# A change to a kernel

A Trainium2 kernel in raw Bass. Each change is traced through the code before it is run; then its result is given, and at the end why.

## The inputs

From the reference program:

~~~python
kernel_name = 'mk_sandwich_d1_jaxref_r8_1482c4'
_drawn_inputs = setup_inputs
def setup_inputs(seed: int=0):
    np.random.seed(seed)
    _w = jnp.asarray
    def _L0_attn_setup():
        import jax, jax.numpy as jnp
        import numpy as np
        B, N, E = (2, 256, 256)
        H, D = (16, 128)
        BASE = 10000.0
        def rope(t, offset=0):
            d = t.shape[-1]
            pos = jnp.arange(t.shape[1], dtype=jnp.float32) + offset
            inv = BASE ** (-jnp.arange(0, d, 2, dtype=jnp.float32) / d)
            ang = pos[:, None] * inv[None, :]
            cos = jnp.cos(ang)[None, :, None, :]
            sin = jnp.sin(ang)[None, :, None, :]
            t1, t2 = (t[..., :d // 2], t[..., d // 2:])
            return jnp.concatenate([t1 * cos - t2 * sin, t2 * cos + t1 * sin], axis=-1)
        key = jax.random.key(seed)
        ks = jax.random.split(key, 6)
        s = lambda k, shape, fan: jax.random.normal(k, shape, jnp.float32) / np.sqrt(fan)
        return {'x': jax.random.normal(ks[0], (B, N, E), jnp.float32), 'Wq': s(ks[1], (H * D, E), E), 'Wkv': s(ks[2], (2 * D, E), E), 'Wkvh': s(ks[3], (2 * H, E), E), 'Wg': s(ks[4], (2 * H, E), E), 'Wout': s(ks[5], (E, H * D), H * D)}
    _L0_attn_in = _L0_attn_setup()
    def _L0_ffn_setup():
        import jax, jax.numpy as jnp
        import numpy as np
        GROUP_SIZE = 64
        def ternary_quant(w_fp32, g=GROUP_SIZE):
            w = w_fp32.astype(jnp.bfloat16)
            w_g = w.reshape(-1, g)
            scale = jnp.clip(jnp.mean(jnp.abs(w_g), axis=-1, keepdims=True), 1e-08, None)
            q = jnp.clip(jnp.round(w_g / scale), -1, 1)
            w_hat = (q * scale).reshape(w.shape)
            return w + jax.lax.stop_gradient(w_hat - w)
        def rms_norm(x):
            eps = jnp.finfo(x.dtype).eps.astype(jnp.float32)
            xf = x.astype(jnp.float32)
            inv = jax.lax.rsqrt(jnp.mean(xf * xf, axis=-1, keepdims=True) + eps)
            return (xf * inv).astype(x.dtype)
        key = jax.random.key(seed)
        k1, k2, k3 = jax.random.split(key, 3)
        B, S, D = (2, 256, 256)
        H = 4 * D
        x = jax.random.normal(k1, (B, S, D), dtype=jnp.float32).astype(jnp.bfloat16)
        w_gate_up = jax.random.normal(k2, (2 * H, D), dtype=jnp.float32) * 0.02
        w_proj = jax.random.normal(k3, (D, H), dtype=jnp.float32) * 0.02
        return {'x': x, 'w_gate_up': w_gate_up, 'w_proj': w_proj}
    _L0_ffn_in = _L0_ffn_setup()
    _d = {'L0_attn_x': _L0_attn_in['x'], 'L0_attn_Wq': _L0_attn_in['Wq'], 'L0_attn_Wkv': _L0_attn_in['Wkv'], 'L0_attn_Wkvh': _L0_attn_in['Wkvh'], 'L0_attn_Wg': _L0_attn_in['Wg'], 'L0_attn_Wout': _L0_attn_in['Wout'], 'L0_ffn_w_gate_up': _L0_ffn_in['w_gate_up'], 'L0_ffn_w_proj': _L0_ffn_in['w_proj']}
    _x0 = _d['L0_attn_x']
    _d['L0_attn_x'] = jax.random.normal(jax.random.fold_in(jax.random.key(seed), 1), (16, 256, 256), dtype=_x0.dtype)
    del _x0
    return _d
def setup_inputs(seed=0):
    import zlib
    import numpy as np
    out = dict(_drawn_inputs(seed))
    spreads = {}
    factors = {}
    for name, (base, spread) in spreads.items():
        noise = np.random.default_rng([zlib.crc32(name.encode()), seed]).standard_normal(out[name].shape)
        drawn = base * np.exp(spread * noise) if base else spread * noise
        out[name] = jnp.asarray(drawn.astype(out[name].dtype))
    for name, factor in factors.items():
        out[name] = (out[name] * factor).astype(out[name].dtype)
    return out
~~~

## The kernel

This version passes the check below. Parts that the changes do not touch are left out, as marked.

~~~python
from contextlib import ExitStack
import numpy as np
import concourse.bass as bass
from concourse import mybir
F32 = mybir.dt.float32
F32R = mybir.dt.float32r
BF16 = mybir.dt.bfloat16
ACT = mybir.ActivationFunctionType
ALU = mybir.AluOpType
AX = mybir.AxisListType
P = 128
BATCH, N, E = 16, 256, 256
H, D = 16, 128
FF = 4 * E
# ... lines 15 to 22 left out
PAIRS = H // HP
# ... lines 24 to 27 left out
LAG = dict(project=0, cos=0, swap=0, key=0, rope=1, score=1, softmax=2, turn=3, value=4, out=5)
DRAIN = LAG["out"] + 3
VH_STEP = 1
FRONT = dict(turn=0, split=0, split_lo=1, keys=1, gates=2, gates_one=2, key_swap=2, key_cos=3, key_sin=3, key_rope=4,
             decay_a=3, decay_b=4, coef=5, weigh=5, sum=5, store=6, made=5, taken=5, turned=6, values_hi=7, values_lo=7, vh=7)
AHEAD = dict(stats_a=3, stats_b=4, invert=5, norm_a=6, norm_b=7)
FIRST = dict(stats_a=0, stats_b=0, invert=0, norm_a=1, norm_b=1, turn=2, split=2, split_lo=3, keys=3, gates=4,
             gates_one=4, key_swap=4, key_cos=5, key_sin=5, key_rope=6, decay_a=5, decay_b=6, coef=6, weigh=6, sum=6,
# ... lines 36 to 47 left out
ROUND = 2 * PAIRS
ROWS_STEP = 1
KH_LEAD = 2
PLACE_DVE = {PAIRS - 6: 0, PAIRS - 4: 1, PAIRS - 2: 2, PAIRS: 3}
PLACE_POOL = {PAIRS: 4, PAIRS + 1: 5}
def sandwich_kernel(nc, x, wq, wkv, wkvh, wg, wout, wgu, wproj, rope, out):
    ctx = ExitStack()
    with ctx:
# ... lines 56 to 60 left out
        wq_hi = sb("wq_hi", [P, ET, H, D], F32R)
        wq_lo = sb("wq_lo", [P, ET, H, D], F32R)
# ... lines 63 to 66 left out
        wo_hi = sb("wo_hi", [P, H, E], F32R)
        wo_lo = sb("wo_lo", [P, H, E], F32R)
        tables = sb("tables", [P, 4, N])
        ident = sb("ident", [P, P])
# ... lines 71 to 80 left out
        vh_col = [sb(f"vh_col{i}", [P, NT, 2 * H]) for i in range(2)]
# ... lines 82 to 99 left out
        q_rot = [carve(HP, N) for _ in range(2)]
        q_cos = [carve(HP, N) for _ in range(2)]
        q_swap = [carve(HP, N) for _ in range(2)]
        kh_all = [carve(HP, N) for _ in range(4)]
# ... lines 104 to 107 left out
        T = [carve(HP, 3 * P) for _ in range(2)]
        k_head = [carve(HP, N) for _ in range(2)]
# ... lines 110 to 112 left out
        gate_e = carve(N)
# ... lines 114 to 116 left out
        kv_cum = [carve(N) for _ in range(2)]
# ... lines 118 to 120 left out
        w_words = [carve(FF // 2) for _ in range(4)]
        w_bf, w_signs, w_other, w_tern = (a.bitcast(BF16) for a in w_words)
        keys_at = used[0]
        keys = [carve(N) for _ in range(2)][::-1]
# ... lines 125 to 130 left out
        QF = 4
        stage_q0 = spare[:, 0:QF * E].rearrange("p (h e) -> p h e", e=E)
        used[0] = w_stage_at
        stage_q1 = carve(H - QF, E)
# ... lines 135 to 140 left out
        w_final = [carve(FF // 2) for _ in range(CHUNKS)]
# ... lines 142 to 145 left out
        hid = [carve(FT, N) for _ in range(2)]
        x2n = [carve(NT, E) for _ in range(2)]
        assert used[0] <= y_at
        used[0] = T_at
        sig = [carve(FC * N) for _ in range(2)]
        zn = [carve(NT, E) for _ in range(2)]
# ... lines 152 to 183 left out
        kh_dram = nc.dram_tensor("kh_rows", [BATCH, H, N], F32, kind="Internal").ap()
        psum = ctx.enter_context(nc.psum_tensor("psum", [P, 8, 512], F32))
        bank = [psum[:, i, :] for i in range(8)]
        Q_BANK, O_BANK, Y_BANK, F_BANK = bank[0], bank[5], bank[6], bank[7]
        S_BANK, PT_BANK = bank[1:3], bank[3:5]
# ... lines 189 to 195 left out
        w_turned, w_hi_done, w_lo_done = sem("w_turned"), sem("w_hi_done"), sem("w_lo_done")
# ... lines 197 to 199 left out
        kg_ready, k_swapped, k_cos_done, k_sin_done, k_ready = (
            sem(k) for k in ("kg_ready", "k_swapped", "k_cos_done", "k_sin_done", "k_ready"))
        gate_exp, gate_one, decay_done, coef_done, kvw_done, cum_done = (
            sem(k) for k in ("gate_exp", "gate_one", "decay_done", "coef_done", "kvw_done", "cum_done"))
# ... lines 204 to 211 left out
        q_ready, q_swapped, q_cosined, q_sined, q_roped = (
            sem(k) for k in ("q_ready", "q_swapped", "q_cosined", "q_sined", "q_roped"))
# ... lines 214 to 219 left out
        wt_rows, wt_in, wt_stored, wt_back = (sem(f"wt_{k}") for k in ("rows", "in", "stored", "back"))
# ... lines 221 to 265 left out
        def chunks_done(c0, of=1):
# ... lines 267 to 289 left out
            for s in range(FDRAIN):
                step(BATCH, s)
        def x2_rows(u, i):
            return x2n[i] if u else xn
        def place_at(g0, s, where):
            if isinstance(g0, int) and g0 + s >= STEPS - PAIRS:
                return where.get(g0 + s - (STEPS - PAIRS))
        def x_tiles(g0):
            return x_batch(g0, NT * E // PAIRS)
# ... lines 299 to 306 stand in the diff
        turns += [(("q", 2 * i), wq_hi, wq_lo) for i in range(H // 2)]
        turns += [(("o", 2 * i), wo_hi, wo_lo) for i in range(H // 2)]
        turns = [(*a, b, max([i + 1 for i in range(n) if turn_banks[i] == b], default=0))
                 for n, (a, b) in enumerate(zip(turns, turn_banks))]
        def turn_target(what, w):
            if what == "kv":
                return w[:, :, :], lambda b: b.rearrange("p (k c) -> p k c", k=ET)
            if what == "hg":
                return w[:, :, 0:4 * H], lambda b: b[:, 0:ET * 4 * H].rearrange("p (k c) -> p k c", k=ET)
# ... lines 316 to 319 left out
        def is_first(g0, s):
            return isinstance(g0, int) and g0 + s == 0
        def later_turns(g0, s):
            if isinstance(g0, int) and g0 == 0 and s + 1 < len(LATER_STEPS):
                return range(LATER_STEPS[s], LATER_STEPS[s + 1])
            return ()
        @block.sync
        def _(sp):
# ... lines 328 to 331 left out
            sp.dma_start(stage_hg[0:2 * H, :], wkvh).then_inc(w_in["hg"], 16)
            sp.dma_start(stage_hg[2 * H:4 * H, :], wg).then_inc(w_in["hg"], 16)
            q_rows = wq.rearrange("(t p) e -> p t e", p=P)
            sp.dma_start(stage_q0, q_rows[:, 0:QF, :]).then_inc(w_in["q0"], 16)
            sp.dma_start(tables[:, :, :], rope).then_inc(tables_in, 16)
            sp.dma_start(X[:, NT:2 * NT, :], tile_rows[:, NT:2 * NT, :]).then_inc(x_second, 16)
            sp.dma_start(stage_q1, q_rows[:, QF:H, :]).then_inc(w_in["q1"], 16)
# ... lines 339 to 345 left out
            def store_kh(c0, par):
                row = kh_flat[bass.ds(address(c0 * (H * N // PAIRS)), H * N)]
                sp.wait_ge(cum_done, c0 + PAIRS)
                sp.dma_start(row.rearrange("(h n) -> h n", n=N), kv_cum[par][0:H, :]).then_inc(kh_stored, 16)
            def spread_kh(g0, p):
                g = g0 + p
                if isinstance(g, int) and not g < STEPS:
                    return
                row = kh_flat[bass.ds(address(g * (H * N // PAIRS)), HP * N)]
                at_least(sp, k_scaled, g - 3)
                if p % PAIRS == 0:
                    sp.wait_ge(kh_stored, g * (16 // PAIRS) + 16)
                elif is_first(g, -1):
                    sp.wait_ge(kh_stored, 16)
                sp.dma_start(kh_all[p % 4], row.rearrange("(h n) -> h n", n=N).partition_broadcast(P))\
                  .then_inc(kh_in[p % 4], 16)
            def batch(g0, par, steps):
                for s in range(steps):
                    if isinstance(g0, int) and g0 == STEPS - PAIRS and s == 0:
                        sp.wait_ge(wt_in, 16 + 16 * CHUNKS)
                        sp.wait_ge(wt_stored, 16 + 16 * CHUNKS)
                        for c in range(CHUNKS):
                            sp.dma_start(w_final[c], tern_dram[c]).then_inc(wt_back, 16)
# ... lines 369 to 375 stand in the diff
                        if c < CHUNKS - ET:
                            o = o.rearrange("p (t e) -> p t e", e=E)
                        sp.dma_start(o, i_).then_inc(wt_rows, 16)
                    if isinstance(g0, int) and g0 == 0 and s == PAIRS - 1:
                        sp.wait_ge(w_turned, len(turns))
                        sp.dma_start(w_stage.rearrange("p (t e) -> p t e", e=E), gu_rows[0]).then_inc(wt_in, 16)
                        sp.dma_start(X[:, half:TILES, :], tile_rows[:, half:TILES, :]).then_inc(x_rest, 16)
                    c0 = chunk_at(g0, s, "next_load")
                    if c0 is not None:
                        rows = rows_flat[bass.ds(address(c0 * (P * FF // ROUND) + P * FF // 2), P * FF)]
                        sp.wait_ge(wt_rows, 16 * CHUNKS)
                        sp.dma_start(w_stage, rows.rearrange("(p f) -> p f", f=FF)).then_inc(wt_in, 16)
                    c0 = chunk_at(g0, s, "store_chunk")
                    if c0 is not None:
                        rows = tern_flat[bass.ds(address(c0 * (P * FF // 2 // ROUND) - P * FF // 4), P * FF // 2)]
# ... lines 391 to 397 stand in the diff
            out_rows = out.rearrange("b (t p) e -> p (b t) e", p=P)
            with sp.Fori(0, BATCH - 3, 2) as u:
                for i in range(2):
                    rows = out_rows[:, bass.ds(address((u + i) * NT), NT), :]
                    sp.wait_ge(res_done, u + i + 1)
                    sp.dma_start(rows, res[i]).then_inc(stored[i], 16)
            sp.wait_ge(res_done, BATCH - 1)
            sp.dma_start(out_rows[:, TILES - 2 * NT:TILES - NT, :], res[0]).then_inc(stored[0], 16)
# ... lines 406 to 411 left out
        def _(pool):
            nc.gpsimd.memset(minus_half[:, :], -0.5).then_inc(zeroed, 1)
            nc.gpsimd.memset(ident[:, :], 0.0).then_inc(zeroed, 1)
# ... lines 415 to 419 left out
            for m in (ident, ident_bf):
# ... lines 421 to 425 left out
            def invert_x(c0):
# ... lines 427 to 430 left out
                nc.gpsimd.tensor_tensor(ln1_minus, ln1_agg[:, :, 0], minus_one, ALU.mult).then_inc(ln1_neg, PAIRS)
# ... lines 432 to 435 left out
                nc.gpsimd.tensor_tensor(ln1_bias, ln1_minus, ln1_rstd, ALU.mult).then_inc(ln1_biased, PAIRS)
            def key_sin(c0):
                pool.wait_ge(k_swapped, c0 + PAIRS)
                nc.gpsimd.tensor_tensor(k_swap, k_swap, sink, ALU.mult).then_inc(k_sin_done, PAIRS)
            def key_rope(c0, par):
                pool.wait_ge(k_sin_done, c0 + PAIRS)
                pool.wait_ge(k_cos_done, c0 + PAIRS)
                at_least(pool, k_scaled, c0 - PAIRS)
                nc.gpsimd.tensor_tensor(keys[par], k_cos, k_swap, ALU.add).then_inc(k_ready, PAIRS)
            def invert_y(c0):
# ... lines 446 to 448 left out
                nc.gpsimd.tensor_tensor(ln2_minus, ln2_agg[:, :, 0], minus_one, ALU.mult).then_inc(ln2_neg, PAIRS)
# ... lines 450 to 453 left out
                nc.gpsimd.tensor_tensor(ln2_bias, ln2_minus, ln2_rstd, ALU.mult).then_inc(ln2_biased, PAIRS)
# ... lines 455 to 458 left out
            def queries_sin(g0, s):
                at = pair_at(g0, s, LAG["rope"])
                if at:
                    g, p, _ = at
                    swap, spread = q_swap[p % 2], sinq.unsqueeze(1).to_broadcast([P, HP, N])
                    pool.wait_ge(q_swapped, g + 1)
                    nc.gpsimd.tensor_tensor(swap, swap, spread, ALU.mult).then_inc(q_sined, 1)
            def queries_add(g0, s):
                at = pair_at(g0, s, LAG["rope"])
                if at:
                    g, p, _ = at
                    pool.wait_ge(q_sined, g + 1)
                    pool.wait_ge(q_cosined, g + 1)
                    at_least(pool, s_ready, (g - 2) * HP + HP)
                    nc.gpsimd.tensor_tensor(q_rot[p % 2], q_cos[p % 2], q_swap[p % 2], ALU.add).then_inc(q_roped, 1)
            def scale_keys(g0, par, s):
                at = pair_at(g0, s, LAG["key"])
                if at:
                    g, p, _ = at
# ... lines 478 to 481 left out
                    nc.gpsimd.tensor_tensor(k_head[p % 2], keys[par].unsqueeze(1).to_broadcast([P, HP, N]), kh_all[p % 4],
                                            ALU.mult).then_inc(k_scaled, 1)
            def normalise(g0, s):
                at = pair_at(g0, s, LAG["softmax"])
                if at:
                    g, p, _ = at
# ... lines 488 to 490 left out
                    nc.gpsimd.tensor_tensor(tb, tb, r.unsqueeze(3).to_broadcast([P, HP, 3, P]), ALU.mult).then_inc(p_ready, 1)
            def weights_scale(g0, s):
                c0 = chunk_at(g0, s, "scale")
                if c0 is not None:
                    pool.wait_ge(wt_summed, chunks_done(c0))
                    nc.gpsimd.tensor_scalar(w_scale, w_sums, 1.0 / GROUP, 1e-8, ALU.mult, ALU.max).then_inc(wt_scaled, ROUND)
                    nc.gpsimd.tensor_scalar(w_half, w_sums, 0.5 / GROUP, 0.5e-8, ALU.mult, ALU.max)\
                        .then_inc(wt_scaled, ROUND)
                    nc.gpsimd.tensor_scalar(w_below, w_sums, -0.5 / GROUP, -0.5e-8, ALU.mult, ALU.min)\
# ... lines 500 to 505 left out
            def invert_x2(u):
# ... lines 507 to 510 left out
                nc.gpsimd.tensor_tensor(x2_minus, x2_agg[:, :, 0], minus_one, ALU.mult).then_inc(x2_neg, 1)
# ... lines 512 to 515 left out
                nc.gpsimd.tensor_tensor(x2_bias, x2_minus, x2_rstd, ALU.mult).then_inc(x2_biased, 1)
            def invert_z(u, i):
# ... lines 518 to 521 left out
                nc.gpsimd.tensor_tensor(z_minus, z_agg[:, :, 0], minus_one, ALU.mult).then_inc(z_neg, 1)
# ... lines 523 to 526 left out
                nc.gpsimd.tensor_tensor(z_bias, z_minus, z_rstd, ALU.mult).then_inc(z_biased, 1)
# ... lines 528 to 539 left out
            def step(u0, s):
# ... lines 541 to 549 left out
                at = unit_at(u0, s, FLAG["out"])
                if at and not last_unit(at[0]):
                    add_x(*at)
                at = unit_at(u0, s, FLAG["z"])
                if at:
                    invert_z(*at)
                at = unit_at(u0, s, FLAG["up"])
                if at:
                    split_hidden(*at, 2)
# ... lines 559 to 565 stand in the diff
                    scale_keys(g0, par, s)
                    c0 = front_at(g0, s, "invert")
                    if c0 is not None:
                        invert_x(c0)
                    c0 = tail_at(g0, s, "invert")
                    if c0 is not None:
                        invert_y(c0)
                    c0 = front_at(g0, s, "key_sin")
                    if c0 is not None:
                        key_sin(c0)
                    c0 = front_at(g0, s, "key_rope")
                    if c0 is not None:
                        key_rope(c0, 1 - par)
                    c0 = tail_at(g0, s, "add")
                    if c0 is not None:
                        residual(c0)
                    weights_scale(g0, s)
                    place_down(g0, s)
                    if first_unit_at(g0, s, "invert"):
                        invert_x2(0)
                    early_unit_step(g0, s, step)
# ... lines 587 to 595 stand in the diff
        def _(pe):
            def three_passes(o, pairs_hi_lo, start=True, stop=True, skip=False):
                passes = [ab for ah, al, bh, bl in pairs_hi_lo for ab in ((ah, bh), (ah, bl), (al, bh))]
                for i, (a, b) in enumerate(passes):
# ... lines 600 to 605 stand in the diff
                at_least(pe, w_lo_done, left)
                came = ("q0" if what[1] < QF else "q1") if kind == "q" else kind
                pe.wait_ge(w_in[came], 32 if kind == "hg" else 16)
                b = bank[b]
                if kind == "kv":
                    blocks = [(b[:, (k * 2 + t) * P:(k * 2 + t + 1) * P], stage_kv[:, t, k * P:(k + 1) * P])
                              for k in range(ET) for t in range(2)]
                elif kind == "hg":
                    blocks = [(b[:, k * 4 * H:(k + 1) * 4 * H], stage_hg[0:4 * H, k * P:(k + 1) * P]) for k in range(ET)]
                elif kind == "q":
                    stage, first = (stage_q0, what[1]) if what[1] < QF else (stage_q1, what[1] - QF)
                    blocks = [(b[:, (k * 2 + j) * P:(k * 2 + j + 1) * P], stage[:, first + j, k * P:(k + 1) * P])
                              for k in range(ET) for j in range(2)]
                else:
                    blocks = [(b[:, (j * ET + t) * P:(j * ET + t + 1) * P],
                               stage_o[:, t, (what[1] + j) * D:(what[1] + j + 1) * D])
                              for j in range(2) for t in range(ET)]
                for o, i_ in blocks:
                    n = i_.shape[0]
                    last = nc.tensor.transpose(o, i_, ident[0:n, 0:n])
                last.then_inc(w_turned, 1)
            def turn_x(c0, par):
                at_least(pe, vh_copied, c0)
                if c0 == 0:
                    for t in range(NT):
                        pe.wait_ge(ln1_done, (t + 1) * (PAIRS // NT))
                        for k in range(ET):
                            last = nc.tensor.transpose(FIRST_BANK[:, k * N + t * P:k * N + (t + 1) * P],
                                                       xn[:, t, k * P:(k + 1) * P], ident[:, :])
# ... lines 635 to 639 left out
                for k in range(ET):
                    for t in range(NT):
                        last = nc.tensor.transpose(F_BANK[:, k * N + t * P:k * N + (t + 1) * P],
                                                   xn[:, t, k * P:(k + 1) * P], ident[:, :])
                last.then_inc(xt_turned, PAIRS)
            def project_keys(c0, par):
                pe.wait_ge(xt_lo_done, c0 + PAIRS)
                xs = [(xt_hi[par][:, k, :], xt_lo[par][:, k, :]) for k in range(ET)]
                three_passes(F_BANK[:, 0:N], [(wkv_hi[:, k, 0:D], wkv_lo[:, k, 0:D], *xs[k]) for k in range(ET)])
                three_passes(F_BANK[:, N:2 * N], [(whg_hi[:, k, :], whg_lo[:, k, :], *xs[k]) for k in range(ET)])\
                    .then_inc(kg_ready, PAIRS)
            def first_keys():
                halves = ((F_BANK[:, 0:N], wkv_hi, wkv_lo, slice(0, D)), (F_BANK[:, N:2 * N], whg_hi, whg_lo, slice(0, P)))
                pe.wait_ge(w_lo_done, 2)
# ... lines 654 to 660 left out
                for o, hi, _, c in halves:
# ... lines 662 to 665 left out
            def project_values(c0, par):
                if c0 > 0:
                    pe.wait_ge(cum_done, c0 + PAIRS)
                b = F_BANK if c0 else FIRST_BANK
# ... lines 670 to 674 left out
            def make_values(c0, par):
                pe.wait_ge(cum_done, c0 + PAIRS)
                three_passes(F_BANK[:, 0:N], [(wkv_hi[:, k, D:2 * D], wkv_lo[:, k, D:2 * D], xt_hi[par][:, k, :],
                                               xt_lo[par][:, k, :]) for k in range(ET)]).then_inc(v_made, PAIRS)
            def turn_values(c0, par):
                pe.wait_ge(v_taken, c0 - PAIRS)
                for t in range(NT):
                    last = nc.tensor.transpose(F_BANK[:, N + t * 2 * H:N + (t + 1) * 2 * H],
                                               kv_cum[par][0:2 * H, t * P:(t + 1) * P], ident[0:2 * H, 0:2 * H])
                last.then_inc(vh_turned, PAIRS)
                for t in range(NT):
                    last = nc.tensor.transpose(F_BANK[:, t * D:(t + 1) * D], v_flat[:, t * P:(t + 1) * P], ident[:, :])
                last.then_inc(v_ready, PAIRS)
            def turn_vh(c0, par):
                pe.wait_ge(cum_done, c0 + PAIRS)
                pe.wait_ge(v_lo_done, c0 + PAIRS)
                for t in range(NT):
                    last = nc.tensor.transpose(F_BANK[:, t * 2 * H:(t + 1) * 2 * H], kv_cum[par][0:2 * H, t * P:(t + 1) * P],
                                               ident[0:2 * H, 0:2 * H])
                last.then_inc(vh_turned, PAIRS)
            def spread_first():
                pe.wait_ge(cum_done, PAIRS)
                for j in range(HP):
                    last = nc.tensor.matmul(S_BANK[0][:, j * N:(j + 1) * N], ident[0:2 * H, j:j + 1].to_broadcast([2 * H, P]),
                                            kv_cum[0][0:2 * H, :], start=True, stop=True, skip_group_check=True)
                last.then_inc(kh_spread, 1)
            def project(g0, par, s):
                at = pair_at(g0, s, LAG["project"])
                if at:
                    g, p, _ = at
                    if p == 0:
                        pe.wait_ge(xt_lo_done, g0 + PAIRS)
                    if g0 == 0:
                        pe.wait_ge(w_lo_done, 3 + p)
                    at_least(pe, q_swapped, g)
                    for j in range(HP):
                        h = p * HP + j
                        last = three_passes(Q_BANK[:, j * N:(j + 1) * N],
                                            [(wq_hi[:, k, h, :], wq_lo[:, k, h, :], xt_hi[par][:, k, :],
                                              xt_lo[par][:, k, :]) for k in range(ET)])
                    last.then_inc(q_ready, 1)
            def score(g0, par, s):
                at = pair_at(g0, s, LAG["score"])
                if at:
                    g, p, _ = at
# ... lines 720 to 722 left out
                    if is_first(g0, g):
                        pe.wait_ge(v_lo_done, PAIRS)
                    for j in range(HP):
                        sj = S_BANK[j]
# ... lines 727 to 731 left out
            def turn(g0, par, s):
                at = pair_at(g0, s, LAG["turn"])
                if at:
                    g, p, _ = at
                    tb = T[p % 2]
                    if isinstance(g0, int) and g == 0:
                        pe.wait_ge(w_lo_done, max(last_turn[3], last_turn[4]))
                    pe.wait_ge(p_ready, g + 1)
                    for j in range(HP):
                        b = PT_BANK[j]
                        at_least(pe, pt_lo_done, head_count(g - 1, j))
                        nc.tensor.transpose(b[:, 0:P], tb[:, j, 2 * P:3 * P], ident[:, :])
                        nc.tensor.transpose(b[:, P:2 * P], tb[:, j, 0:P], ident[:, :])
                        nc.tensor.transpose(b[:, 2 * P:3 * P], tb[:, j, P:2 * P], ident[:, :]).then_inc(pt_ready, 1)
            def value(g0, par, s):
                at = pair_at(g0, s, LAG["value"])
                if at:
# ... lines 749 to 753 left out
                    if isinstance(g0, int) and g == 0:
                        pe.wait_ge(w_lo_done, last_turn[5])
# ... lines 756 to 760 left out
            def project_out(g0, par, s):
                at = pair_at(g0, s, LAG["out"])
                if at:
# ... lines 764 to 767 left out
                    if isinstance(g0, int) and g < H // HP:
                        pe.wait_ge(w_lo_done, len(turns))
# ... lines 770 to 778 left out
            def weights_turn(g0, s):
                c0 = chunk_at(g0, s, "turn")
                if c0 is not None:
                    b = F_BANK.bitcast(BF16)
# ... lines 783 to 787 left out
            def up(u, i, c):
                if c == 0:
                    pe.wait_ge(x2_lo_done, u + 1)
                if u == 0 and c == 0:
                    pe.wait_ge(q_swapped, STEPS)
# ... lines 793 to 808 left out
            def turn_x2(u, i):
# ... lines 810 to 813 left out
                for k in range(ET):
                    for t in range(NT):
                        last = nc.tensor.transpose(F_BANK[:, k * N + t * P:k * N + (t + 1) * P],
                                                   x2_rows(u, i)[:, t, k * P:(k + 1) * P], ident[:, :])
# ... lines 818 to 843 left out
            def step(u0, s):
# ... lines 845 to 856 left out
                        sum_tiles(u, i, range(FC))
                at = unit_at(u0, s, FLAG["up"])
                if at:
                    up(*at, 2)
                at = unit_at(u0, s, FLAG["turn"])
                if at and at[0] > 0:
                    turn_x2(*at)
                at = unit_at(u0, s, FLAG["up"])
                if at:
# ... lines 866 to 875 stand in the diff
                    if c0 is not None:
                        turn_vh(c0, 1 - par)
                    c0 = front_at(g0, s, "keys")
                    if c0 is not None:
                        project_keys(c0, 1 - par)
                    weights_turn(g0, s)
# ... lines 882 to 890 stand in the diff
                        turn_x(c0, 1 - par)
                    c0 = front_at(g0, s, "values")
                    if c0 is not None:
                        project_values(c0, 1 - par)
                    c0 = front_at(g0, s, "made")
                    if c0 is not None:
                        make_values(c0, 1 - par)
                    c0 = front_at(g0, s, "turned")
                    if c0 is not None:
                        turn_values(c0, 1 - par)
                    if first_unit_at(g0, s, "turn"):
                        turn_x2(0, 0)
                    project_out(g0, par, s)
                    if first_unit_at(g0, s, "up"):
# ... lines 905 to 912 stand in the diff
            over_batches(pe, batch)
            over_units(pe, step)
        @block.scalar
        def _(act):
            def weight_hi(i):
                what, hi, _, b, _ = turns[i]
                o, view = turn_target(what, hi)
                act.wait_ge(w_turned, i + 1)
                nc.scalar.activation(o, view(bank[b]), ACT.Copy).then_inc(w_hi_done, 1)
# ... lines 922 to 934 left out
            def split_x(c0, par):
                act.wait_ge(xt_turned, c0 + PAIRS)
                at_least(act, q_ready, c0 - PAIRS)
                nc.scalar.activation(xt_hi[par][:, :, :].rearrange("p k n -> p (k n)"), F_BANK if c0 else FIRST_BANK, ACT.Copy)\
                    .then_inc(xt_hi_done, PAIRS)
            def swap_keys(c0):
                act.wait_ge(gate_one, c0 + PAIRS)
                at_least(act, k_ready, c0)
                nc.scalar.activation(k_swap[0:D // 2, :], F_BANK[D // 2:D, 0:N], ACT.Copy).then_inc(k_swapped, PAIRS // 2)
                nc.scalar.activation(k_swap[D // 2:D, :], F_BANK[0:D // 2, 0:N], ACT.Copy).then_inc(k_swapped, PAIRS // 2)
            def gates(c0):
                act.wait_ge(kg_ready, c0 + PAIRS)
                nc.scalar.activation(F_BANK[2 * H:4 * H, N:2 * N], F_BANK[2 * H:4 * H, N:2 * N], ACT.Exp, scale=-1.0)\
                    .then_inc(gate_exp, PAIRS)
            def copy_first():
                act.wait_ge(kh_spread, 1)
                nc.scalar.activation(kh_all[0].rearrange("p h n -> p (h n)"), S_BANK[0], ACT.Copy).then_inc(kh_in[0], 16)
            def values_hi(c0, par):
                act.wait_ge(v_ready, c0 + PAIRS)
                at_least(act, o_ready, c0 - PAIRS)
                nc.scalar.activation(vals_hi[par][:, :, :].rearrange("p t d -> p (t d)"),
                                     (F_BANK if c0 else FIRST_BANK)[:, 0:N], ACT.Copy)\
                    .then_inc(v_hi_done, PAIRS)
            def take_values(c0):
                act.wait_ge(v_made, c0 - PAIRS)
                at_least(act, v_ready, c0)
                nc.scalar.activation(v_flat, F_BANK[:, 0:N], ACT.Copy).then_inc(v_taken, PAIRS)
# ... lines 962 to 965 left out
            def swap(g0, s):
                at = pair_at(g0, s, LAG["swap"])
                if at:
                    g, p, _ = at
# ... lines 970 to 973 left out
                    nc.scalar.activation(flat[0:half, :], Q_BANK[half:D, :], ACT.Copy)
                    nc.scalar.activation(flat[half:D, :], Q_BANK[0:half, :], ACT.Copy).then_inc(q_swapped, 1)
            def exponent(g0, s):
                at = pair_at(g0, s, LAG["softmax"])
                if at:
                    g, p, _ = at
# ... lines 980 to 988 left out
            def split_pt(g0, par, s):
                at = pair_at(g0, s, LAG["turn"])
                if at:
# ... lines 992 to 996 left out
                    for j in range(HP):
                        h, b = H + p * HP + j, PT_BANK[j]
# ... lines 999 to 1002 left out
            def split_o(g0, s):
                at = pair_at(g0, s, LAG["value"])
                if at:
                    g, p, _ = at
# ... lines 1007 to 1015 left out
            def weights_copy(g0, s):
                c0 = chunk_at(g0, s, "copy")
                if c0 is not None:
                    act.wait_ge(wt_turned, chunks_done(c0))
                    nc.scalar.activation(w_turned_bf.bitcast(BF16), F_BANK.bitcast(BF16), ACT.Copy).then_inc(wt_copied, ROUND)
# ... lines 1021 to 1051 left out
            def split_x2(u, i):
# ... lines 1053 to 1056 left out
                nc.scalar.activation(x2_hi[i][:, :, :].rearrange("p k n -> p (k n)"), F_BANK, ACT.Copy)\
# ... lines 1058 to 1087 left out
            def batch(g0, par, steps):
                for s in range(steps):
# ... lines 1090 to 1094 left out
                    c0 = tail_at(g0, s, "copy")
                    if c0 is not None:
                        copy_y(c0)
                    c0 = front_at(g0, s, "values_hi")
                    if c0 is not None:
                        values_hi(c0, 1 - par)
                    if g0 < STEPS:
                        split_o(g0, s)
                    split_pt(g0, par, s)
# ... lines 1104 to 1109 stand in the diff
                    c0 = front_at(g0, s, "key_swap")
                    if c0 is not None:
                        swap_keys(c0)
                    for t, stage in enumerate(("norm_a", "norm_b")):
                        c0 = tail_at(g0, s, stage)
                        if c0 is not None:
                            norm_y(c0, (t,))
                        c0 = front_at(g0, s, stage)
                        if c0 is not None:
# ... lines 1119 to 1122 left out
                    weights_cast(g0, s)
                    if first_unit_at(g0, s, "norm"):
                        norm_x2(0, 0)
                    if first_unit_at(g0, s, "split"):
                        split_x2(0, 0)
                    if first_unit_at(g0, s, "up"):
                        activate(0, 0, 0)
                    early_unit_step(g0, s, step)
# ... lines 1131 to 1138 stand in the diff
            weight_hi(0)
            norm_x(0, range(NT))
            weight_hi(1)
            split_x(0, 0)
            weight_hi(2)
            gates(0)
            swap_keys(0)
            over_batches(act, batch)
            over_units(act, step)
        @block.vector
        def _(dve):
            nc.vector.memset(whg_hi[:, :, 4 * H:P].bitcast(F32), 0.0).then_inc(ln2_done, PAIRS)
            nc.vector.memset(whg_lo[:, :, 4 * H:P].bitcast(F32), 0.0).then_inc(x1_done, PAIRS)
            nc.vector.memset(ones[:, :], 1.0).then_inc(wt_copied, ROUND)
            nc.vector.memset(gate_mark, 0.0).then_inc(wt_stored, 16)
            def weight_lo(i):
                what, hi, lo, b, _ = turns[i]
                o, view = turn_target(what, lo)
                dve.wait_ge(w_hi_done, i + 1)
                nc.vector.tensor_tensor(o, view(bank[b]), turn_target(what, hi)[0].bitcast(F32), ALU.subtract)\
                    .then_inc(w_lo_done, 1)
# ... lines 1160 to 1171 left out
            def split_x(c0, par):
                dve.wait_ge(xt_hi_done, c0 + PAIRS)
                nc.vector.tensor_tensor(xt_lo[par][:, :, :].rearrange("p k n -> p (k n)"), F_BANK if c0 else FIRST_BANK,
                                        xt_hi[par][:, :, :].rearrange("p k n -> p (k n)").bitcast(F32), ALU.subtract)\
                    .then_inc(xt_lo_done, PAIRS)
            rows = slice(0, 2 * H)
            def keys_cos(c0):
                dve.wait_ge(k_swapped, c0 + PAIRS)
                dve.wait_ge(gate_exp, c0 + PAIRS)
                at_least(dve, k_ready, c0)
                nc.vector.tensor_tensor(k_cos, F_BANK[:, 0:N], cosk, ALU.mult).then_inc(k_cos_done, PAIRS)
            def gates_one(c0):
                dve.wait_ge(gate_exp, c0 + PAIRS)
# ... lines 1185 to 1202 stand in the diff
                    .then_inc(kvw_done, PAIRS)
            def sum_kv(c0, par):
                dve.wait_ge(kvw_done, c0 + PAIRS)
                at_least(dve, kh_stored, c0 * (16 // PAIRS) - 16)
                nc.vector.tensor_tensor_scan(kv_cum[par][rows, :], ones[rows, :].to_broadcast([2 * H, N]), F_BANK[rows, N:2 * N],
                                             0.0, ALU.mult, ALU.add)\
                    .then_inc(cum_done, PAIRS)
            def values_lo(c0, par):
                dve.wait_ge(v_hi_done, c0 + PAIRS)
                nc.vector.tensor_tensor(vals_lo[par][:, :, :].rearrange("p t d -> p (t d)"), (F_BANK if c0 else FIRST_BANK)[:, 0:N],
                                        vals_hi[par][:, :, :].rearrange("p t d -> p (t d)").bitcast(F32), ALU.subtract)\
                    .then_inc(v_lo_done, PAIRS)
            def copy_vh(c0, par):
# ... lines 1216 to 1219 left out
                nc.vector.tensor_copy(vh_col[par][:, :, :].rearrange("p t h -> p (t h)"), F_BANK[:, first:first + NT * 2 * H])\
# ... lines 1221 to 1229 left out
            def queries_cos(g0, s):
                at = pair_at(g0, s, LAG["cos"])
                if at:
                    g, p, _ = at
                    dve.wait_ge(q_ready, g + 1)
                    at_least(dve, q_roped, g - 1)
                    nc.vector.tensor_tensor(q_cos[p % 2], heads(Q_BANK, N), cosq.unsqueeze(1).to_broadcast([P, HP, N]),
                                            ALU.mult).then_inc(q_cosined, 1)
            def maxima(g0, s, j):
                at = pair_at(g0, s, LAG["score"])
                if at:
                    g, p, _ = at
# ... lines 1242 to 1246 left out
                    nc.vector.tensor_tensor_reduce(tb[:, j, 0:2 * P], S_BANK[j][:, 0:2 * P], mask[:, :], -1.0, -MASKED,
                                                   ALU.add, ALU.min, nmax[p % 4][:, 2 * j:2 * j + 1])
                    nc.vector.tensor_tensor_reduce(tb[:, j, 2 * P:3 * P], S_BANK[j][:, 2 * P:3 * P], mask[:, P:2 * P], -1.0,
                                                   -MASKED, ALU.add, ALU.min, nmax[p % 4][:, 2 * j + 1:2 * j + 2])\
                        .then_inc(s_max, 1)
            def invert_sums(g0, s):
                at = pair_at(g0, s, LAG["softmax"])
                if at:
                    g, p, _ = at
                    dve.wait_ge(p_exp, head_count(g, HP - 1))
                    nc.vector.reciprocal(heads(rinv[p % 4], 2), rsum[p % 4].unsqueeze(2).to_broadcast([P, 2 * HP, 2]))\
                        .then_inc(p_inv, 1)
            def split_pt(g0, par, s, j):
                at = pair_at(g0, s, LAG["turn"])
                if at:
                    g, p, back = at
                    vh, h, b = vh_col[par ^ back], H + p * HP + j, PT_BANK[j]
                    dve.wait_ge(pt_hi_done, head_count(g, j))
                    at_least(dve, o_ready, g - 1)
                    for t, (o, i) in enumerate(((slice(j * N, (j + 1) * N), slice(0, N)),
                                                (slice(HP * N + j * P, HP * N + (j + 1) * P), slice(N, N + P)))):
                        last = nc.vector.scalar_tensor_tensor(pt_lo[p % 2][:, o], b[:, i], vh[:, t, h:h + 1],
                                                              pt_hi[p % 2][:, o].bitcast(F32), ALU.mult, ALU.subtract)
                    last.then_inc(pt_lo_done, 1)
            def split_o(g0, s):
                at = pair_at(g0, s, LAG["value"])
                if at:
                    g, p, _ = at
# ... lines 1275 to 1304 left out
            def weights_sign(g0, s):
                c0 = chunk_at(g0, s, "sign")
                if c0 is not None:
                    dve.wait_ge(wt_decided, chunks_done(c0))
                    nc.vector.tensor_tensor(heads(w_signs, GROUP), heads(w_signs, GROUP), spread_groups(w_scale), ALU.mult)\
# ... lines 1310 to 1328 left out
            def multiply(u, i, c):
# ... lines 1330 to 1334 left out
                nc.vector.tensor_tensor(hid[i][:, tiles, :].rearrange("p f n -> p (f n)"), sig[c % 2], bank[c % 2 * 2 + 1],
                                        ALU.mult).then_inc(h_ready, 1)
# ... lines 1337 to 1352 left out
            def sum_floor(u, i):
                dve.wait_ge(sum_ready, u + 1)
                at_least(dve, z_eps, u - 1)
                nc.vector.tensor_scalar(z_floor[i], O_BANK[:, 0:NT], LN_EPS / FF, LN_EPS * RMS_EPS, ALU.mult, ALU.add)\
# ... lines 1357 to 1375 left out
            def split_x2(u, i):
                dve.wait_ge(x2_hi_done, u + 1)
                nc.vector.tensor_tensor(x2_lo[i][:, :, :].rearrange("p k n -> p (k n)"), F_BANK,
# ... lines 1379 to 1411 left out
            def batch(g0, par, steps):
                if isinstance(g0, int) and g0 == 0:
                    dve.wait_ge(x_second, 16)
                for s in range(steps):
# ... lines 1416 to 1424 left out
                    if c0 is not None:
                        keys_cos(c0)
                    for half, stage in enumerate(("decay_a", "decay_b")):
                        c0 = front_at(g0, s, stage)
                        if c0 is not None:
                            decays(c0, half)
# ... lines 1431 to 1467 left out
                    if not is_first(g0, s):
# ... lines 1469 to 1475 left out
                    if is_first(g0, s - VH_STEP):
# ... lines 1477 to 1480 left out
                    if is_first(g0, s):
                        values_lo(0, 0)
                        weight_lo(LATER)
                    elif is_first(g0, s - 1):
                        for i in range(LATER + 1, LATER_STEPS[2]):
                            weight_lo(i)
                    else:
                        for i in later_turns(g0, s):
# ... lines 1489 to 1491 left out
                        multiply(0, 0, 0)
                    early_unit_step(g0, s, step)
            dve.wait_ge(x_first, 16)
            stats_x(0, range(NT))
            gather_x(0)
            weight_lo(0)
            weight_lo(1)
            split_x(0, 0)
# ... lines 1500 to 1512 stand in the diff
def rope_tables():
    d = np.arange(0, D, 2, dtype=np.float32)
    inv = (ROPE_BASE ** (-d.astype(np.float64) / D)).astype(np.float32)
    ang = (np.arange(N, dtype=np.float32)[None, :] * inv[:, None]).astype(np.float64)
    cos, sin = np.cos(ang), np.sin(ang)
    c, s = np.concatenate([cos, cos]), np.concatenate([-sin, sin])
    return np.stack([c, s, c / np.sqrt(D), s / np.sqrt(D)], axis=1).astype(np.float32)
_INS = ["L0_attn_x", "L0_attn_Wq", "L0_attn_Wkv", "L0_attn_Wkvh", "L0_attn_Wg", "L0_attn_Wout", "L0_ffn_w_gate_up",
# ... lines 1521 to 1531 left out
~~~

## The check

Each version is built for the chip and then run in the instruction-level simulator with its race detector on. The run must end, and the outputs must be finite and agree with the reference within bounds. A version can fail by a data race, a semaphore race, a deadlock, NaN or inf, wrong values, a read of memory that it has not written, or a refusal by the build. The simulator fills memory that was never written with NaN and refuses most reads of bytes that still belong to an earlier tile.

## Change 1, to the kernel above

~~~diff
--- before.py
+++ after.py
@@ -299,8 +299,8 @@
         def x_batch(u, size=NT * E):
             flat = X[:, :, :].rearrange("p t e -> p (t e)")
             return flat[:, bass.ds(u * size, NT * E)].rearrange("p (t e) -> p t e", e=E)
-        turn_banks = (0, 1, 3, 4, 5, 6, 3, 4, 5, 6, 3, 4, 5, 6, 5, 6, 5, 6)
-        LATER, LATER_STEPS = 2 + QF // 2, (4, 7, 11, 14, 17, 18)
+        turn_banks = (0, 1, 3, 4, 5, 6, 3, 4, 5, 6, 3, 4, 5, 6, 3, 5, 6, 6)
+        LATER, LATER_STEPS = 2 + QF // 2, (4, 7, 11, 15, 17, 18)
         FIRST_BANK = S_BANK[1]
         last_turn = {b: max(i for i, other in enumerate(turn_banks) if other == b) + 1 for b in turn_banks}
         turns = [("kv", wkv_hi, wkv_lo), ("hg", whg_hi, whg_lo)]
@@ -369,7 +369,8 @@
                     c0 = front_at(g0, s, "store")
                     if c0 is not None:
                         store_kh(c0, 1 - par)
-                    spread_kh(g0, s + KH_LEAD)
+                    if not is_first(g0, s) and not is_first(g0, s - 1):
+                        spread_kh(g0, s + KH_LEAD)
                     if isinstance(g0, int) and g0 == 0 and s >= ROWS_STEP and s < ROWS_STEP + CHUNKS:
                         c = min(1 + s - ROWS_STEP, CHUNKS - 1)
                         o, i_ = rows_dram[1 + s - ROWS_STEP], pr_rows[c - (CHUNKS - ET)] if c >= CHUNKS - ET else gu_rows[c]
@@ -391,7 +392,7 @@
                         sp.wait_ge(wt_copied, chunks_done(c0) + ROUND)
                         sp.dma_start(rows.rearrange("(p f) -> p f", f=FF // 2), w_turned_bf).then_inc(wt_stored, 16)
             store_kh(0, 0)
-            for p in range(1, KH_LEAD):
+            for p in range(1, KH_LEAD + 2):
                 spread_kh(0, p)
             sp.dma_start(X[:, 2 * NT:half, :], tile_rows[:, 2 * NT:half, :]).then_inc(x_half, 16)
             over_batches(sp, batch)
@@ -559,7 +560,10 @@
                     split_hidden(*at, 3)
             def batch(g0, par, steps):
                 for s in range(steps):
-                    if not is_first(g0, s - 1):
+                    if is_first(g0, s - 1) or is_first(g0, s - 2):
+                        queries_sin(g0, s + 1)
+                        queries_add(g0, s + 1)
+                    elif not is_first(g0, s - 3):
                         queries_sin(g0, s)
                         queries_add(g0, s)
                     normalise(g0, s)
@@ -587,9 +591,9 @@
             invert_x(0)
             pool.wait_ge(tables_in, 16)
             key_sin(0)
-            key_rope(0, 0)
             queries_sin(0, LAG["rope"])
             queries_add(0, LAG["rope"])
+            key_rope(0, 0)
             over_batches(pool, batch)
             over_units(pool, step)
         @block.tensor
@@ -600,6 +604,9 @@
                     last = nc.tensor.matmul(o, a, b, start=start and i == 0, stop=stop and i == len(passes) - 1,
                                             skip_group_check=skip)
                 return last
+            def keep_busy(b, count):
+                for _ in range(count):
+                    nc.tensor.transpose(b[:, 0:P], ident[:, :], ident[:, :])
             def turn_weight(i):
                 what, _, _, b, left = turns[i]
                 kind = what if isinstance(what, str) else what[0]
@@ -866,10 +873,16 @@
                     up(*at, 3)
             def batch(g0, par, steps):
                 for s in range(steps):
+                    if is_first(g0, s - 3):
+                        project(g0, par, s)
                     turn(g0, par, s)
                     value(g0, par, s)
-                    project(g0, par, s)
+                    if not is_first(g0, s - 3):
+                        project(g0, par, s)
                     score(g0, par, s)
+                    if is_first(g0, s - 3):
+                        for i in later_turns(g0, s):
+                            turn_weight(i)
                     if is_first(g0, s - VH_STEP):
                         turn_vh(0, 0)
                     c0 = front_at(g0, s, "vh_late")
@@ -882,9 +895,12 @@
                     if is_first(g0, s):
                         turn_weight(3)
                         project_values(0, 0)
-                    for i in later_turns(g0, s):
-                        turn_weight(i)
+                    if not is_first(g0, s - 3):
+                        for i in later_turns(g0, s):
+                            turn_weight(i)
                     if is_first(g0, s):
+                        pe.wait_ge(q_swapped, 1)
+                        keep_busy(Q_BANK, 12)
                         spread_first()
                     c0 = front_at(g0, s, "turn")
                     if c0 is not None:
@@ -905,8 +921,11 @@
                         up(0, 0, 0)
                     early_unit_step(g0, s, step)
             pe.wait_ge(consts, 3)
+            keep_busy(F_BANK, 9)
             turn_weight(0)
+            keep_busy(F_BANK, 2)
             turn_weight(1)
+            keep_busy(F_BANK, 4)
             turn_x(0, 0)
             turn_weight(2)
             first_keys()
@@ -1104,6 +1123,9 @@
                     if g0 == STEPS:
                         split_o(g0, s)
                     swap(g0, s)
+                    if not is_first(g0, s) and not is_first(g0, s - 1):
+                        for i in later_turns(g0, s):
+                            weight_hi(i)
                     c0 = front_at(g0, s, "split")
                     if c0 is not None:
                         split_x(c0, 1 - par)
@@ -1131,8 +1153,9 @@
                     if is_first(g0, s):
                         weight_hi(3)
                         values_hi(0, 0)
-                    for i in later_turns(g0, s):
-                        weight_hi(i)
+                    if is_first(g0, s) or is_first(g0, s - 1):
+                        for i in later_turns(g0, s):
+                            weight_hi(i)
                     if is_first(g0, s):
                         copy_first()
                     weights_copy(g0, s)
@@ -1185,18 +1208,21 @@
                 at_least(dve, decay_done, c0)
                 nc.vector.tensor_scalar(gate_e[rows, :], F_BANK[2 * H:4 * H, N:2 * N], 1.0, None, ALU.add)\
                     .then_inc(gate_one, PAIRS)
+            def decay_rows(c0):
+                return F_BANK[2 * H:4 * H, N:2 * N] if c0 else S_BANK[0][2 * H:4 * H, 0:N]
             def decays(c0, half):
                 tokens = slice(half * P, (half + 1) * P)
                 dve.wait_ge(gate_one, c0 + PAIRS)
                 if half == 0:
-                    dve.wait_ge(k_swapped, c0 + PAIRS)
-                nc.vector.reciprocal(F_BANK[2 * H:4 * H, N:2 * N][:, tokens], gate_e[rows, tokens])\
-                    .then_inc(decay_done, PAIRS // 2)
+                    if c0 == 0:
+                        dve.wait_ge(w_lo_done, 2)
+                    else:
+                        dve.wait_ge(k_swapped, c0 + PAIRS)
+                nc.vector.reciprocal(decay_rows(c0)[:, tokens], gate_e[rows, tokens]).then_inc(decay_done, PAIRS // 2)
             def coefs(c0):
                 dve.wait_ge(decay_done, c0 + PAIRS)
                 nc.vector.tensor_tensor_scan(coef[rows, :], ones[2 * H:4 * H, :].to_broadcast([2 * H, N]),
-                                             F_BANK[2 * H:4 * H, N:2 * N], 1.0, ALU.mult, ALU.mult)\
-                    .then_inc(coef_done, PAIRS)
+                                             decay_rows(c0), 1.0, ALU.mult, ALU.mult).then_inc(coef_done, PAIRS)
             def weigh_kv(c0):
                 dve.wait_ge(coef_done, c0 + PAIRS)
                 nc.vector.tensor_tensor(F_BANK[rows, N + 1:2 * N], F_BANK[rows, N + 1:2 * N], coef[rows, 0:N - 1], ALU.mult)\
@@ -1500,13 +1526,13 @@
             weight_lo(2)
             gates_one(0)
             dve.wait_ge(tables_in, 16)
+            decays(0, 0)
             queries_cos(0, 0)
-            keys_cos(0)
-            decays(0, 0)
             decays(0, 1)
             coefs(0)
             weigh_kv(0)
             sum_kv(0, 0)
+            keys_cos(0)
             weight_lo(3)
             over_batches(dve, batch)
             over_units(dve, step)
~~~

### Trace

1. The hunks, in the diff's order.
 - `turn_banks` and `LATER_STEPS`: turn 14 goes from bank 5 to 3, 15 from 6 to 5, 16 from 5 to 6. Turn 14 moves from step 3 to step 2.
 - SP: `spread_kh` for p = 2, 3 moves into the preamble (`kh_all`, `kh_in`).
 - Pool: `queries_sin`/`queries_add` run a step early at steps 1 and 2, and `key_rope(0, 0)` follows the first pair's queries.
 - PE: `keep_busy` transposes into F_BANK (bank 7) and Q_BANK (bank 0). At step 3 `project` and `later_turns` move earlier.
 - ACT: `weight_hi` from step 2 on moves to just after `swap`.
 - DVE: for batch 0 the decays go to S_BANK[0] (bank 1), and their `k_swapped` wait becomes `w_lo_done` 2. In the preamble `keys_cos(0)` moves behind `sum_kv(0, 0)`.

2. Turn banks. Is a bank taken before its last reader? The uses are bank 3: turns 2, 6, 10, 14; bank 4: 3, 7, 11; bank 5: 4, 8, 12, 15; bank 6: 5, 9, 13, 16, 17. So `last_turn` is 15, 12, 16 and 18. `at_least(pe, w_lo_done, left)` gives turn 14 a wait of 11, turn 15 of 13, turn 16 of 14, turn 17 of 17. `turn` of pair 0 at step 3 waits for max(15, 12) = 15, and `weight_lo(14)` is in DVE step 2. `value` at step 4 waits for 16, reached in step 3. `project_out` waits for 18, reached through step 4. The DVE list at step 1 still ends at `LATER_STEPS[2]` = 11. These counts agree.

3. Does the moved `weight_hi` make a cycle? In step 2 ACT does `swap` for pair 2, then waits for turns 11 to 14. PE reaches those after `project(2)` and `score(1)`. `score(1)` needs q_roped 2, which Pool makes in its step 1 from `swap(1)`. In step 3 PE does `project(3)`, `turn(0)`, `score(2)`, then turns 15 and 16; ACT's `split_pt` for pair 0 precedes `weight_hi(15)` and of these needs only `turn(0)`. Increments of `w_hi_done` keep index order. No cycle appears in the printed lines.

4. SP. p = 1 waits for `kh_stored` 16 and p = 2, 3 follow it on the same queue. `k_scaled, g - 3` is at most 0, and slots 1, 2, 3 are fresh. Step 2 issues p = 4 into slot 0 with `k_scaled` 1. Each p is issued once.

5. Pool. The preamble does pair 0; step 0 asks for pair -1, so nothing; step 1 does pair 1, step 2 pair 2, step 3 none, step 4 pair 3. At step 2 `s_ready` must be (2 - 2)·2 + 2 = 2, which PE's step 1 score gives. `key_rope(0, 0)` now follows waits for q_swapped 1 and q_cosined 1. Those come from `project(0)`, DVE's `queries_cos(0, 0)` and ACT's `swap(0)`; none of the printed waits among them needs `k_ready` beyond 0. It closes.

6. `keep_busy`. Bank 7 takes 9 + 2 + 4 transposes of `ident` before `first_keys` writes it, all on PE, after `consts` 3. The Trainium skill states that MATMULs start and complete in program order. In step 0, Q_BANK is overwritten after `pe.wait_ge(q_swapped, 1)`. Is `queries_cos` finished reading by then? Lines 970 to 973 of `swap` are left out, but `project` rests on the same `q_swapped` count to overwrite this bank. No new exposure is shown.

7. Decays in bank 1. Turn 1 wrote it; `weight_hi(1)` and `weight_lo(1)` read it; `dve.wait_ge(w_lo_done, 2)` covers both. Only turn 1 uses bank 1 before `spread_first`, which waits for `cum_done`, after `coefs` has read the decays. Rows 32 to 63, 256 fp32 columns, stay within the bank, and the coefficient scan takes one PSUM input. The relocation itself is sound.

8. The removed wait covered more than the reciprocal. Before, DVE waited for `k_swapped` in `keys_cos(0)` and again in `decays(0, 0)`, so `coefs`, `weigh_kv` and `sum_kv` all came after ACT's two `swap_keys` reads. Now DVE runs `gates_one`, `decays(0, 0)`, `queries_cos`, `decays(0, 1)`, `coefs`, `weigh_kv`, `sum_kv`, and only then the `k_swapped` wait in `keys_cos`.

9. Accesses: ACT's second copy reads `F_BANK[0:D // 2, 0:N]`, partitions 0 to 63 of bank 7. `weigh_kv` reads and writes `F_BANK[rows, N + 1:2 * N]`, partitions 0 to 31 of bank 7, and `sum_kv` reads there. Columns differ; bank and quadrant 0 are the same. The Trainium skill's PSUM page says any pairing of two engines on one bank and quadrant collides, disjoint columns included, and that guarding must go by bank and quadrant.

10. Does another chain order them? ACT starts `swap_keys(0)` on `gate_one`, which DVE posts before the decays. DVE's waits up to `weigh_kv` are `tables_in`, `gate_one`, `w_lo_done` 2, `q_ready` 1, `decay_done` and `coef_done`. `q_ready` 1 comes from `project(0)`, the first work of PE's step 0, whose waits are `xt_lo_done` and `w_lo_done` 3; DVE posts both, off ACT work that precedes `swap_keys`. PE's `q_swapped` wait comes only after `project(0)`. So nothing makes ACT's copies finish before `weigh_kv`. The reciprocals, `queries_cos` and the scan give distance in time, not order. The old `k_swapped` wait in `decays` also guarded disjoint columns, so this bank is kept apart deliberately elsewhere.

11. Late `keys_cos`. Can `turn_vh(0, 0)` overwrite F_BANK columns 0 to 63 before it reads? `cum_done` no longer covers it, but `turn_vh` also waits for `v_lo_done`, posted by `values_lo(0, 0)`, behind `keys_cos` on the strict-FIFO DVE queue. It closes.

12. Weighing. Counts, banks of the turns and the queues' waits hold, and no wrong data is forced. The one fault found is the lost order between `swap_keys(0)` on ACT and `weigh_kv(0)`/`sum_kv` on DVE in bank 7, quadrant 0. It is possible rather than certain to overlap in time, and the bytes are disjoint, so a detector that goes by bytes or by actual overlap could let it through. The forecast is a race reported as a PSUM bank conflict.

Verdict before the run: it fails with a data race (chance of passing: 40 in 100).

### Result

The version failed with a data race.

~~~text
PsumBankConflict: PSUM bank conflict (core 0): DVE READ(psum) and the earlier Activation READ(psum) both use PSUM bank 7, partitions 0-31, and nothing orders them: the earlier instruction is Activation instruction #9 and engine DVE is only synchronized with Activation instructions through #7.
Prior Instruction I-12054 : ACT Activation out=[dt.float32@arena_set+992512:[[15360, 64], [1, 256]]] in=[dt.float32@psum_set+3584:[[4096, 64], [1, 256]], 0, 1, 0] func=ActivationFunctionType.Copy  update:S[k_swapped]+=4
Current Instruction I-16030 : DVE TensorTensor out=[dt.float32@psum_set+3841:[[4096, 32], [1, 255]]] in=[dt.float32@psum_set+3841:[[4096, 32], [1, 255]], dt.float32@arena_set+10240:[[15360, 32], [1, 255]]] op=AluOpType.mult  update:S[kvw_done]+=8
~~~

## Trying a fix

Steps 8 to 10 found this fault. ACT #9, with `k_swapped` += 4, is the second copy of `swap_keys(0)`; DVE's multiply, with `kvw_done` += 8, is `weigh_kv(0)`. Synchronization through #7 is only `gates(0)`. A wait for both copies must precede the multiply.

~~~diff
--- before.py
+++ after.py
@@ -1531,4 +1531,5 @@
             decays(0, 1)
             coefs(0)
+            dve.wait_ge(k_swapped, PAIRS)
             weigh_kv(0)
             sum_kv(0, 0)
~~~

`k_swapped` reaches `PAIRS` only after both copies, so neither `weigh_kv(0)` nor `sum_kv(0, 0)` can meet them in bank 7. ACT's copies need `gate_one`, posted earlier by DVE, so no cycle arises. The early decays in bank 1 and the late `keys_cos(0)` stay. The remaining risk is a second fault hidden by the first, in the moved turns, the early `spread_kh` loads or left-out lines such as those of `swap`; the counts traced so far favour a pass. Chance of passing: 84 in 100.

The patched version passed the check.

The run confirms that waiting for `k_swapped` at `PAIRS` before `weigh_kv(0)` closes the race; the patched version was not run on a chip. It cures the fault and gives up only the overlap of `weigh_kv(0)` and `sum_kv(0, 0)` with ACT's two copies. The wait inside `keys_cos(0)` now adds no order. Placing `keys_cos(0)` before `weigh_kv(0)` would give the same order through its own wait; that was not run. The moved turns and `keep_busy` were not tested alone.

## Why change 1 failed

The rule that decides is bank and quadrant, reads included, as the Trainium skill's PSUM page has it. Before the change the `k_swapped` waits in `keys_cos(0)` and `decays(0, 0)` protected these lines. On a chip an actual overlap would raise `PSUM_COLLISION`, and colliding reads mostly get wrong data; a write that collides only with a read landed intact there. Whether these overlap in time was not run.

The trace in hindsight. Steps 8 to 10 decided it, and they hold. Step 12's open doubt, that a detector going by bytes could let disjoint columns through, is settled: this checker objects by bank and partitions, two reads included. Step 6 leaned on `swap` lines that are left out, and step 3 limits itself to printed lines. No second fault showed. The patched version keeps the new turn banks, the `keep_busy` transposes and the decays in bank 1 and passes, which supports them together and for the simulator only.

To carry over. When a reorder drops or postpones a semaphore wait, list every later instruction on that engine that the wait also held back. Where no other chain of waits orders such an instruction, test it against the other engine's accesses: by bytes in SBUF, and by PSUM bank and 32-partition quadrant, disjoint columns and reads included.
